# A change to a kernel

A Trainium2 kernel in Tile for eight cores. Each change is traced through the code before it is run; then its result is given, and at the end why.

## The inputs

From the reference program:

~~~python
kernel_name = 'mk_xattn_ffn_d1_seqx_r4_a95ef8'
~~~

The reference program's inputs, by name, type and shape, before any split over the cores:

~~~text
x: bfloat16 [8, 256, 512]
ctx_512: bfloat16 [8, 256, 128]
L0_ffn_gate_w: bfloat16 [512, 8]
L0_ffn_w_gate: bfloat16 [8, 512, 352]
L0_ffn_w_up: bfloat16 [8, 512, 352]
L0_ffn_w_down: bfloat16 [8, 352, 512]
L0_ffn_sw_gate: bfloat16 [512, 704]
L0_ffn_sw_up: bfloat16 [512, 704]
L0_ffn_sw_down: bfloat16 [704, 512]
~~~

## The kernel

This version passes the check below.

~~~python
import concourse.bass as bass
import concourse.tile as tile
from concourse import mybir
from concourse.masks import make_identity
from concourse.libnrt import PhysicalAddress
from concourse.replica_groups import get_dma_mask_from_physical, logical_to_physical_core_id
ACT = mybir.ActivationFunctionType
ALU = mybir.AluOpType
BF = mybir.dt.bfloat16
F32 = mybir.dt.float32
I32 = mybir.dt.int32
MESH = ("core_a", "core_b", "hbm")
def input_shard_spec():
    return {"x": (MESH, None, None), "ctx_512": (MESH, None, None)}
def route_to(arm, rank):
    first = arm.logical - arm.logical % 8
    phys = logical_to_physical_core_id(first + rank, arm.node_id_4)
    pa = PhysicalAddress.from_phys(phys)
    return pa.pnc, arm.pa.rid, get_dma_mask_from_physical(arm.pa.phys, phys)
def kernel(tc, ins, outs):
    nc = tc.nc
    x, ctx, out = ins["x"], ins["ctx_512"], outs[0]
    with (
        tc.sbuf_pool(name="wts", bufs=1) as wp,
        tc.sbuf_pool(name="const", bufs=1) as cp,
        tc.sbuf_pool(name="work", bufs=2) as sp,
        tc.sbuf_pool(name="hid", bufs=3) as hp,
        tc.psum_pool(name="ps_sc", bufs=2) as ps_sc,
        tc.psum_pool(name="ps_1", bufs=1) as ps_1,
        tc.psum_pool(name="ps_m", bufs=2) as ps_m,
    ):
        x_sb = cp.tile([128, 2, 512], BF, name="x_sb")
        nc.sync.dma_start(x_sb[:, 0, :], x[0, 0:128, :])
        ctx_sb = cp.tile([128, 2, 128], BF, name="ctx_sb")
        nc.scalar.dma_start(ctx_sb[:], ctx[0].rearrange("(n p) c -> p n c", p=128))
        nc.sync.dma_start(x_sb[:, 1, :], x[0, 128:256, :])
        gw = wp.tile([128, 4, 8], BF, name="gw")
        nc.scalar.dma_start(gw[:], ins["L0_ffn_gate_w"].rearrange("(k p) e -> p k e", p=128))
        wg_s = wp.tile([128, 4, 704], BF, name="wg_s")
        wu_s = wp.tile([128, 4, 704], BF, name="wu_s")
        wd_s = wp.tile([128, 6, 512], BF, name="wd_s")
        nc.sync.dma_start(wg_s[:], ins["L0_ffn_sw_gate"].rearrange("(k p) h -> p k h", p=128))
        nc.sync.dma_start(wu_s[:], ins["L0_ffn_sw_up"].rearrange("(k p) h -> p k h", p=128))
        nc.sync.dma_start(wd_s[:, 0:5, :], ins["L0_ffn_sw_down"][0:640, :].rearrange("(t p) d -> p t d", p=128))
        nc.sync.dma_start(wd_s[0:64, 5, :], ins["L0_ffn_sw_down"][640:704, :])
        wdn = ins["L0_ffn_w_down"].rearrange("e h d -> (e h) d")
        wg_r = wp.tile([128, 4, 2816], BF, name="wg_r")
        wu_r = wp.tile([128, 4, 2816], BF, name="wu_r")
        wd_r = wp.tile([128, 22, 512], BF, name="wd_r")
        for e in range(8):
            nc.sync.dma_start(wg_r[:, :, e * 352 : (e + 1) * 352], ins["L0_ffn_w_gate"][e].rearrange("(k p) h -> p k h", p=128))
            nc.sync.dma_start(wu_r[:, :, e * 352 : (e + 1) * 352], ins["L0_ffn_w_up"][e].rearrange("(k p) h -> p k h", p=128))
            a, b = (352 * e) // 128, (352 * (e + 1)) // 128
            nc.sync.dma_start(wd_r[:, a:b, :], wdn[a * 128 : b * 128, :].rearrange("(t p) d -> p t d", p=128))
        E_T = mybir.EngineType
        with tc.manual_schedule(engines={E_T.PE, E_T.Activation, E_T.DVE, E_T.Pool}):
            _body(tc, nc, out, x_sb, ctx_sb, gw, wg_s, wu_s, wd_s, wg_r, wu_r, wd_r, cp, sp, hp, ps_sc, ps_1, ps_m)
K2_MAX = 192.0
def _body(tc, nc, out, x_sb, ctx_sb, gw, wg_s, wu_s, wd_s, wg_r, wu_r, wd_r, cp, sp, hp, ps_sc, ps_1, ps_m):
    E_T = mybir.EngineType
    jm = cp.tile([128, 128], I32, name="jm")
    nc.gpsimd.iota(jm[:], pattern=[[1, 128]], base=0, channel_multiplier=-1)
    pidx = cp.tile([128, 1], I32, name="pidx")
    nc.gpsimd.iota(pidx[:], pattern=[[0, 1]], base=0, channel_multiplier=1)
    vaug = cp.tile([128, 2, 8, 17], BF, name="vaug")
    nc.gpsimd.memset(vaug[:], 1.0)
    mhalf = cp.tile([128, 1], F32, name="mhalf")
    nc.vector.memset(mhalf[:], -0.5)
    ones = cp.tile([128, 1], BF, name="ones")
    nc.vector.memset(ones[:], 1.0)
    ident = cp.tile([128, 128], BF, name="ident")
    nc.vector.tensor_scalar(ident[:], jm[:], 0, None, ALU.is_equal)
    podd = cp.tile([128, 1], I32, name="podd")
    nc.vector.tensor_scalar(podd[:], pidx[:], 4, 1, ALU.logical_shift_right, ALU.bitwise_and)
    msk = cp.tile([128, 2], F32, name="msk")
    nc.vector.tensor_copy(msk[:, 1:2], podd[:])
    nc.vector.tensor_scalar(msk[:, 0:1], msk[:, 1:2], -1.0, 1.0, ALU.mult, ALU.add)
    sq = cp.tile([128, 16, 16], F32, name="sq")
    nc.scalar.activation(sq[:].rearrange("p h d -> p (h d)"), ctx_sb[:].rearrange("p n c -> p (n c)"), ACT.Square)
    kT_ps = ps_m.tile([128, 2, 128], BF, name="kT_ps", tag="m")
    for tt in range(2):
        nc.tensor.transpose(kT_ps[:, tt, :], ctx_sb[:, tt, :], ident[:])
    kT = cp.tile([128, 2, 256], BF, name="kT")
    for p in range(2):
        nc.scalar.activation(kT[:, p, :], kT_ps[:].rearrange("p a b -> p (a b)"), ACT.Copy, scale=msk[:, p : p + 1])
    qs, qT = [None, None], [None, None]
    n_st = {}
    def stats(st):
        st6 = sp.tile([128, 6], F32, name="st6")
        nc.vector.bn_stats(st6[:], x_sb[:, st, :])
        mv = sp.tile([128, 2], F32, name="mv")
        nc.vector.bn_aggr(mv[:], st6[:])
        n_st[st] = (mv, rstd_of(mv))
    def rstd_of(mv):
        ve = sp.tile([128, 1], F32, name="ve")
        nc.vector.tensor_scalar(ve[:], mv[:, 1:2], 1e-5, None, ALU.add)
        rs = sp.tile([128, 1], F32, name="rs")
        nc.gpsimd.tensor_tensor(rs[:], ve[:], mhalf[:], ALU.pow)
        return rs
    def queries(st, before_evac=None):
        mv, rs = n_st[st]
        q = cp.tile([128, 4, 8, 16], BF, name=f"q{st}")
        nc.vector.tensor_scalar(
            q[:].rearrange("p g j d -> p j g d"), x_sb[:, st, :].rearrange("p (j g d) -> p j g d", j=8, g=4), mv[:, 0:1], rs[:], ALU.subtract, ALU.mult
        )
        qT_ps = ps_m.tile([128, 4, 128], BF, name="qT_ps", tag="m")
        for g in range(4):
            nc.tensor.transpose(qT_ps[:, g, :], q[:, g].rearrange("p j d -> p (j d)"), ident[:])
        if before_evac is not None:
            before_evac()
        t = cp.tile([128, 2, 512], BF, name=f"qT{st}")
        nc.vector.tensor_copy(t[:, 0, :], qT_ps[:].rearrange("p g s -> p (g s)"))
        nc.vector.tensor_copy(t[:, 1, :], t[:, 0, :])
        qs[st], qT[st] = q, t
    flag = cp.tile([1, 1], I32, name="flag")
    regs = []
    def check_keys():
        k2 = sp.tile([128, 16], F32, name="k2")
        nc.vector.reduce_sum(k2[:], sq[:], axis=mybir.AxisListType.X)
        big = sp.tile([128, 16], BF, name="big")
        nc.vector.tensor_scalar(big[:], k2[:], K2_MAX, None, ALU.is_le)
        big1 = sp.tile([128, 1], BF, name="big1")
        nc.vector.tensor_reduce(big1[:], big[:], axis=mybir.AxisListType.X, op=ALU.min)
        cnt = ps_1.tile([1, 1], F32, name="cnt", tag="y")
        nc.tensor.matmul(cnt[:], lhsT=big1[:], rhs=ones[:], start=True, stop=True)
        nc.scalar.activation(flag[:], cnt[:], ACT.Copy)
    def load_flag():
        regs.append(nc.values_load(flag[0:1, 0:1], engines=[E_T.PE, E_T.DVE], min_val=0, max_val=128))
    def shift_scores(st):
        with tc.If(regs[0] < 128, preferred_fallthrough_block=False):
            q, t = qs[st], qT[st]
            km = sp.tile([128, 2, 256], BF, name="km")
            on = sp.tile([128, 2], F32, name="on")
            oi = sp.tile([128, 1], I32, name="oi")
            for p in range(2):
                nc.vector.tensor_scalar(km[:, p, :], kT[:, p, :], msk[:, p : p + 1], None, ALU.mult)
                nc.vector.tensor_scalar(oi[:], pidx[:], 30, None, ALU.bitwise_and)
                nc.vector.tensor_scalar(on[:, p : p + 1], oi[:], 16 * (1 - p), None, ALU.is_equal)
                nc.vector.tensor_scalar(kT[:, p, :], km[:, p, :], on[:, p : p + 1], None, ALU.add)
            mx = sp.tile([128, 4, 4, 2], F32, name="mx")
            for r in range(4):
                for p in range(2):
                    sc = ps_sc.tile([128, 4, 256], F32, name="sc_t", tag="sc")
                    for g in range(4):
                        nc.tensor.matmul(
                            sc[:, g, :],
                            lhsT=t[32 * r : 32 * r + 32, 0, g * 128 : g * 128 + 128],
                            rhs=km[32 * r : 32 * r + 32, p, :],
                            start=True, stop=True, tile_position=(32 * r, 0),
                        )
                    nc.vector.reduce_max(mx[:, :, r, p : p + 1].rearrange("p g o -> p (g o)"), sc[:], axis=mybir.AxisListType.X)
            q2 = sp.tile([128, 4, 4, 2, 16], BF, name="q2")
            neg = sp.tile([128, 4, 4, 2], F32, name="neg")
            hi = sp.tile([128, 4, 4, 2], BF, name="hi")
            lo = sp.tile([128, 4, 4, 2], BF, name="lo")
            nc.vector.tensor_scalar(neg[:], mx[:], -1.0, None, ALU.mult)
            nc.vector.tensor_copy(hi[:], neg[:])
            nc.vector.tensor_tensor(lo[:], neg[:], hi[:], ALU.subtract)
            for p in range(2):
                nc.vector.tensor_copy(q2[:].rearrange("p g r q d -> p (g r q d)"), q[:].rearrange("p g j d -> p (g j d)"))
                nc.vector.tensor_copy(q2[:, :, :, 1 - p, 0], hi[:, :, :, p])
                nc.vector.tensor_copy(q2[:, :, :, 1 - p, 1], lo[:, :, :, p])
                qT2 = ps_m.tile([128, 4, 128], BF, name="qT2", tag="m")
                for g in range(4):
                    nc.tensor.transpose(qT2[:, g, :], q2[:, g].rearrange("p r q d -> p (r q d)"), ident[:])
                nc.vector.tensor_copy(t[:, p, :], qT2[:].rearrange("p g s -> p (g s)"))
    Es, x1s, s6s, xTs, cbs, mvs = {}, {}, {}, {}, {}, {}
    CH = [(rr, p, tt) for rr in range(2) for p in range(2) for tt in range(2)]
    def att_init(st):
        Es[st] = cp.tile([128, 2, 8, 4, 128], BF, name=f"E{st}")
        x1s[st] = cp.tile([128, 512], F32, name=f"x1_{st}")
        s6s[st] = cp.tile([128, 2, 6], F32, name=f"st6b{st}")
    def score_mm(st, c, r2, dst):
        rr, p, tt = CH[c]
        r = rr * 2 + r2
        nc.tensor.matmul(
            dst, lhsT=kT[32 * r : 32 * r + 32, p, tt * 128 : tt * 128 + 128], rhs=qT[st][32 * r : 32 * r + 32, p, :],
            start=True, stop=True, tile_position=(32 * r, 0),
        )
    def chunk(st, c):
        rr, p, tt = CH[c]
        Ev = Es[st][:].rearrange("p n (r q) g s -> p n r q (g s)", q=2)
        sc = ps_sc.tile([128, 2, 512], F32, name="sc", tag="sc")
        for r2 in range(2):
            score_mm(st, c, r2, sc[:, r2, :])
        nc.scalar.activation(Ev[:, tt, rr * 2 : rr * 2 + 2, p, :], sc[:], ACT.Exp, scale=0.25)
    def half_chunk(st, c, r2):
        rr, p, tt = CH[c]
        Ev = Es[st][:].rearrange("p n (r q) g s -> p n r q (g s)", q=2)
        sc = ps_1.tile([128, 512], F32, name="sch", tag="sch")
        score_mm(st, c, r2, sc[:])
        nc.scalar.activation(Ev[:, tt, rr * 2 + r2, p, :], sc[:], ACT.Exp, scale=0.25)
    pvs = {}
    def pv_mm(st, rr, p):
        if p == 0:
            pvs[st] = ps_m.tile([128, 16, 17], F32, name="pv", tag="m")
        pv = pvs[st]
        for j in (4 * rr + p, 4 * rr + 2 + p):
            for g in range(4):
                for tt in range(2):
                    nc.tensor.matmul(pv[:, (j % 4) * 4 + g, :], lhsT=Es[st][:, tt, j, g, :], rhs=vaug[:, tt, j, :], start=tt == 0, stop=tt == 1)
    def att_out(st, rr):
        pv = pvs[st]
        rec = sp.tile([128, 16, 1], F32, name="rec")
        nc.vector.reciprocal(rec[:], pv[:, :, 16:17])
        h = slice(rr * 256, rr * 256 + 256)
        at = sp.tile([128, 16, 16], F32, name="at")
        nc.vector.tensor_tensor(at[:], pv[:, :, 0:16], rec[:].broadcast_to([128, 16, 16]), ALU.mult)
        nc.vector.tensor_tensor(x1s[st][:, h], at[:].rearrange("p h d -> p (h d)"), x_sb[:, st, h], ALU.add)
        nc.vector.bn_stats(s6s[st][:, rr, :], x1s[st][:, h])
    def ln2(st):
        mv = sp.tile([128, 2], F32, name="mvb")
        nc.vector.bn_aggr(mv[:], s6s[st][:])
        mvs[st] = (mv, rstd_of(mv))
    def xt(st):
        mv, rs = mvs[st]
        xn = sp.tile([128, 512], BF, name="xn")
        xT_ps = ps_m.tile([128, 4, 128], BF, name="xT_ps", tag="m")
        xT = cp.tile([128, 4, 128], BF, name=f"xT{st}")
        for rr in range(2):
            h = slice(rr * 256, rr * 256 + 256)
            nc.vector.tensor_scalar(xn[:, h], x1s[st][:, h], mv[:, 0:1], rs[:], ALU.subtract, ALU.mult)
            for k in (2 * rr, 2 * rr + 1):
                nc.tensor.transpose(xT_ps[:, k, :], xn[:, k * 128 : (k + 1) * 128], ident[:])
        nc.vector.tensor_copy(xT[:], xT_ps[:])
        xTs[st] = xT
    combs = {}
    def route(st):
        xT = xTs[st]
        lg = ps_m.tile([128, 8], F32, name="lg", tag="m")
        for k in range(4):
            nc.tensor.matmul(lg[:], lhsT=xT[:, k, :], rhs=gw[:, k, :], start=k == 0, stop=k == 3)
        lgs = sp.tile([128, 8], F32, name="lgs")
        nc.vector.tensor_copy(lgs[:], lg[:])
        top = sp.tile([128, 8], F32, name="top")
        nc.vector.max(top[:], lgs[:])
        sh = sp.tile([128, 8], F32, name="sh")
        nc.vector.tensor_scalar(sh[:], lgs[:], top[:, 0:1], None, ALU.subtract)
        ex = sp.tile([128, 8], F32, name="ex")
        sm = sp.tile([128, 1], F32, name="sm")
        nc.scalar.activation(ex[:], sh[:], ACT.Exp, accum_out=sm[:])
        mk = sp.tile([128, 8], F32, name="mk")
        nc.vector.tensor_scalar(mk[:], lgs[:], top[:, 1:2], 0.5, ALU.is_ge, ALU.mult)
        rc = sp.tile([128, 1], F32, name="rc")
        nc.vector.reciprocal(rc[:], sm[:])
        comb = sp.tile([128, 8], BF, name="comb")
        nc.vector.scalar_tensor_tensor(comb[:], ex[:], rc[:], mk[:], ALU.mult, ALU.mult)
        combs[st] = comb
    def spread(st):
        comb = combs[st]
        cb = cp.tile([128, 8, 128], BF, name=f"cb{st}")
        for hf in range(2):
            cb_ps = ps_m.tile([128, 4, 128], F32, name="cb_ps", tag="m")
            for e in range(4):
                nc.tensor.matmul(cb_ps[:, e, :], lhsT=comb[:, hf * 4 + e : hf * 4 + e + 1].broadcast_to([128, 128]), rhs=ident[:], start=True, stop=True)
            nc.scalar.activation(cb[:, hf * 4 : hf * 4 + 4, :], cb_ps[:], ACT.Copy)
        cbs[st] = cb
    every = cp.tile([128, 8, 2, 512], BF, name="every")
    mine = cp.tile([128, 2, 512], BF, name="mine")
    size = lambda t: 64 if t == ("s", 5) else 128
    S_T, R_T = [("s", i) for i in range(6)], [("r", i) for i in range(22)]
    class Group:
        def __init__(self, st, tiles):
            self.st, self.tiles = st, tiles
        def up(self):
            st, grp, n = self.st, self.tiles, len(self.tiles)
            self.gu = gu = ps_sc.tile([128, 2, 4, 128], F32, name="gu", tag="sc")
            for w, (ws, wr) in enumerate(((wg_s, wg_r), (wu_s, wu_r))):
                for i, t in enumerate(grp):
                    src, m = (ws if t[0] == "s" else wr), size(t)
                    for k in range(4):
                        nc.tensor.matmul(gu[0:m, w, i, :], lhsT=src[:, k, t[1] * 128 : t[1] * 128 + m], rhs=xTs[st][:, k, :], start=k == 0, stop=k == 3)
        def act(self):
            st, grp, gu = self.st, self.tiles, self.gu
            th = hp.tile([128, 4, 128], F32, name="th")
            s1 = hp.tile([128, 4, 128], BF, name="s1")
            s2 = hp.tile([128, 4, 128], BF, name="s2")
            if st == 0:
                hh = hp.tile([128, 4, 128], BF, name="hh", bufs=4)
            else:
                hh = hp.tile([128, 4, 128], BF, name="hh1", bufs=9)
            self.hh = hh
            segs = []
            for i, t in enumerate(grp):
                key = (size(t), t[0])
                if segs and segs[-1][2] == key:
                    segs[-1][1] = i + 1
                else:
                    segs.append([i, i + 1, key])
            for a, b, (m, kind) in segs:
                nc.scalar.activation(th[0:m, a:b, :], gu[0:m, 0, a:b, :], ACT.Tanh, scale=0.5)
                nc.vector.scalar_tensor_tensor(s1[0:m, a:b, :], th[0:m, a:b, :], 1.0, gu[0:m, 0, a:b, :], ALU.add, ALU.mult)
                if kind == "s":
                    nc.vector.scalar_tensor_tensor(hh[0:m, a:b, :], s1[0:m, a:b, :], 0.5, gu[0:m, 1, a:b, :], ALU.mult, ALU.mult)
                else:
                    nc.vector.tensor_tensor(s2[0:m, a:b, :], s1[0:m, a:b, :], gu[0:m, 1, a:b, :], ALU.mult)
            rects = []
            for i, t in enumerate(grp):
                p0 = 0 if t[0] == "r" else 128
                while p0 < 128:
                    e = (t[1] * 128 + p0) // 352
                    p1 = min(128, (e + 1) * 352 - t[1] * 128, 64 if p0 == 32 else 128)
                    if rects and rects[-1][2:] == [0, 128, e] and (p0, p1) == (0, 128):
                        rects[-1][1] = i + 1
                    else:
                        rects.append([i, i + 1, p0, p1, e])
                    p0 = p1
            for a, b, p0, p1, e in rects:
                nc.vector.tensor_tensor(
                    hh[p0:p1, a:b, :], s2[p0:p1, a:b, :], cbs[st][p0:p1, e : e + 1, :].broadcast_to([p1 - p0, b - a, 128]), ALU.mult
                )
        def down(self, y, h, first, last):
            for i, t in enumerate(self.tiles):
                m = size(t)
                nc.tensor.matmul(
                    y, lhsT=self.hh[0:m, i, :], rhs=(wd_s if t[0] == "s" else wd_r)[0:m, t[1], h],
                    start=first and i == 0, stop=last and i == len(self.tiles) - 1,
                )
    def send(cc, n, st, h):
        for arm in tc.SwitchCoreId([E_T.Pool, E_T.SP]):
            rank = arm.logical % 8
            pid, rid, mask = route_to(arm, 0)
            cc.remote_dma(every[:, rank, st, h], mine[:, st, h], remote_sem=cc.sems[n], pid=pid, routing_id=rid, dma_engine_mask=mask)
            if rank == 0:
                first = arm.logical
                total = sum(
                    bin(get_dma_mask_from_physical(logical_to_physical_core_id(first + r, arm.node_id_4), arm.pa.phys)).count("1")
                    for r in range(8)
                )
                cc.wait_inc(cc.sems[n], total, acquire=[every[:, :, st, h]])
                w = h.stop - h.start
                nb = 4 if w == 512 else 8
                for b in range(0, 8, nb):
                    nc.sync.dma_start(
                        out[b : b + nb, st * 128 : st * 128 + 128, h].rearrange("b p d -> p b d"), every[:, b : b + nb, st, h]
                    )
    stats(0)
    check_keys()
    queries(0, load_flag)
    nc.gpsimd.tensor_copy(vaug[:, :, :, 0:16], ctx_sb[:].rearrange("p n (j d) -> p n j d", d=16))
    shift_scores(0)
    att_init(0)
    att_init(1)
    chunk(0, 0)
    chunk(0, 1)
    stats(1)
    chunk(0, 2)
    queries(1)
    shift_scores(1)
    chunk(0, 3)
    pv_mm(0, 0, 0)
    chunk(0, 4)
    chunk(0, 5)
    pv_mm(0, 0, 1)
    att_out(0, 0)
    chunk(0, 6)
    chunk(0, 7)
    pv_mm(0, 1, 0)
    chunk(1, 0)
    chunk(1, 1)
    pv_mm(0, 1, 1)
    att_out(0, 1)
    ln2(0)
    chunk(1, 2)
    chunk(1, 3)
    pv_mm(1, 0, 0)
    xt(0)
    pv_mm(1, 0, 1)
    g0 = [Group(0, (S_T + R_T)[i : i + 4]) for i in range(0, 28, 4)]
    t1 = R_T + S_T
    cuts = [0, 4, 8, 12, 16, 20, 24, 26, 28]
    g1 = [Group(1, t1[a:b]) for a, b in zip(cuts, cuts[1:])]
    ALL = slice(0, 512)
    with tc.collective(replica_groups=[list(range(8))], shared_outs=[every[:]], sems=3) as cc:
        y0 = ps_1.tile([128, 512], F32, name="y0", tag="y")
        def down0(i):
            g0[i].down(y0[:], ALL, i == 0, i == 6)
        g0[0].up()
        route(0)
        att_out(1, 0)
        g0[0].act()
        half_chunk(1, 4, 0)
        spread(0)
        g0[1].up()
        half_chunk(1, 4, 1)
        g0[1].act()
        down0(0)
        half_chunk(1, 5, 0)
        g0[2].up()
        half_chunk(1, 5, 1)
        g0[2].act()
        pv_mm(1, 1, 0)
        down0(1)
        half_chunk(1, 6, 0)
        g0[3].up()
        half_chunk(1, 6, 1)
        g0[3].act()
        half_chunk(1, 7, 0)
        down0(2)
        half_chunk(1, 7, 1)
        g0[4].up()
        pv_mm(1, 1, 1)
        att_out(1, 1)
        ln2(1)
        g0[4].act()
        down0(3)
        xt(1)
        g0[5].up()
        route(1)
        g0[5].act()
        down0(4)
        spread(1)
        g0[6].up()
        g0[6].act()
        down0(5)
        g1[0].up()
        g1[0].act()
        g1[1].up()
        down0(6)
        nc.vector.tensor_tensor(mine[:, 0, :], y0[:], x1s[0][:], ALU.add)
        g1[1].act()
        send(cc, 0, 0, ALL)
        A, B = slice(0, 256), slice(256, 512)
        ya = ps_1.tile([128, 512], F32, name="ya", tag="y")
        yb = ps_1.tile([128, 512], F32, name="yb", tag="sch")
        n = len(g1)
        def downa(i):
            g1[i].down(ya[:, 0:256], A, i == 0, i == n - 1)
        def downb(i):
            g1[i].down(yb[:, 0:256], B, i == 0, i == n - 1)
        for i in range(2, n):
            g1[i].up()
            g1[i].act()
            downa(i - 2)
        downa(n - 2)
        for i in range(0, 4):
            downb(i)
        downa(n - 1)
        nc.vector.tensor_tensor(mine[:, 1, A], ya[:, 0:256], x1s[1][:, A], ALU.add)
        send(cc, 1, 1, A)
        for i in range(4, n):
            downb(i)
        nc.vector.tensor_tensor(mine[:, 1, B], yb[:, 0:256], x1s[1][:, B], ALU.add)
        send(cc, 2, 1, B)
~~~

## The check

Each version is built for the chip and then run in the instruction-level simulator with its race detector on. The run must end, and the outputs must be finite and agree with the reference within bounds. A version can fail by a data race, a semaphore race, a deadlock, NaN or inf, wrong values, a read of memory that it has not written, or a refusal by the build. The simulator fills memory that was never written with NaN and refuses most reads of bytes that still belong to an earlier tile. Tile gives a tile its slot at its first write; tiles of one tag take their slots in the order in which the code first writes them, while other ready work may be reordered; a deadlock over slots is found when the kernel is built. The race detector takes semaphore waits and drains, with what follows from them, as order. Queue order serves between TensorE's matmuls and transposes, except in the row-tile case below; on another engine it does not order a compute instruction's write after an earlier compute instruction's read, whatever the distance. It also counts as data races, when nothing orders them, two engines on one PSUM bank and 32-partition quadrant, reads included; two matmuls from different row tiles of one tiling mode into one bank and quadrant; and two Pool instructions in which different Q7 cores both read or both write the same 16 partitions, the cores being counted from each operand's start partition. A wait on an engine's compute instruction covers its earlier compute instructions. Most reads of SBUF or PSUM bytes last written under another tensor's name are refused, padding included.

## Change 1, to the kernel above

~~~diff
--- before.py
+++ after.py
@@ -27,7 +27,7 @@
         tc.sbuf_pool(name="hid", bufs=3) as hp,
         tc.psum_pool(name="ps_sc", bufs=2) as ps_sc,
         tc.psum_pool(name="ps_1", bufs=1) as ps_1,
-        tc.psum_pool(name="ps_m", bufs=2) as ps_m,
+        tc.psum_pool(name="ps_m", bufs=1) as ps_m,
     ):
         x_sb = cp.tile([128, 2, 512], BF, name="x_sb")
         nc.sync.dma_start(x_sb[:, 0, :], x[0, 0:128, :])
@@ -35,7 +35,7 @@
         nc.scalar.dma_start(ctx_sb[:], ctx[0].rearrange("(n p) c -> p n c", p=128))
         nc.sync.dma_start(x_sb[:, 1, :], x[0, 128:256, :])
         gw = wp.tile([128, 4, 8], BF, name="gw")
-        nc.scalar.dma_start(gw[:], ins["L0_ffn_gate_w"].rearrange("(k p) e -> p k e", p=128))
+        nc.sync.dma_start(gw[:], ins["L0_ffn_gate_w"].rearrange("(k p) e -> p k e", p=128))
         wg_s = wp.tile([128, 4, 704], BF, name="wg_s")
         wu_s = wp.tile([128, 4, 704], BF, name="wu_s")
         wd_s = wp.tile([128, 6, 512], BF, name="wd_s")
@@ -66,6 +66,8 @@
     nc.gpsimd.memset(vaug[:], 1.0)
     mhalf = cp.tile([128, 1], F32, name="mhalf")
     nc.vector.memset(mhalf[:], -0.5)
+    junk = cp.tile([128, 512], BF, name="junk")
+    nc.vector.memset(junk[:], 0.0)
     ones = cp.tile([128, 1], BF, name="ones")
     nc.vector.memset(ones[:], 1.0)
     ident = cp.tile([128, 128], BF, name="ident")
@@ -75,60 +77,66 @@
     msk = cp.tile([128, 2], F32, name="msk")
     nc.vector.tensor_copy(msk[:, 1:2], podd[:])
     nc.vector.tensor_scalar(msk[:, 0:1], msk[:, 1:2], -1.0, 1.0, ALU.mult, ALU.add)
+    def warm(n):
+        w = ps_1.tile([128, 512], F32, name="warm", tag="y")
+        for _ in range(n):
+            nc.tensor.matmul(w[:], lhsT=ident[:], rhs=junk[:], start=True, stop=True)
+    warm(5)
     sq = cp.tile([128, 16, 16], F32, name="sq")
     nc.scalar.activation(sq[:].rearrange("p h d -> p (h d)"), ctx_sb[:].rearrange("p n c -> p (n c)"), ACT.Square)
-    kT_ps = ps_m.tile([128, 2, 128], BF, name="kT_ps", tag="m")
+    kT_ps = ps_1.tile([128, 2, 128], BF, name="kT_ps", tag="sch")
     for tt in range(2):
         nc.tensor.transpose(kT_ps[:, tt, :], ctx_sb[:, tt, :], ident[:])
     kT = cp.tile([128, 2, 256], BF, name="kT")
     for p in range(2):
         nc.scalar.activation(kT[:, p, :], kT_ps[:].rearrange("p a b -> p (a b)"), ACT.Copy, scale=msk[:, p : p + 1])
-    qs, qT = [None, None], [None, None]
+    qs, qT = {}, {}
     n_st = {}
+    def rstd_of(mv):
+        rs = sp.tile([128, 1], F32, name="rs")
+        ve = sp.tile([128, 1], F32, name="ve")
+        nc.vector.tensor_scalar(ve[:], mv[:, 1:2], 1e-5, None, ALU.add)
+        nc.gpsimd.tensor_tensor(rs[:], ve[:], mhalf[:], ALU.pow)
+        return rs
     def stats(st):
         st6 = sp.tile([128, 6], F32, name="st6")
         nc.vector.bn_stats(st6[:], x_sb[:, st, :])
         mv = sp.tile([128, 2], F32, name="mv")
         nc.vector.bn_aggr(mv[:], st6[:])
         n_st[st] = (mv, rstd_of(mv))
-    def rstd_of(mv):
-        ve = sp.tile([128, 1], F32, name="ve")
-        nc.vector.tensor_scalar(ve[:], mv[:, 1:2], 1e-5, None, ALU.add)
-        rs = sp.tile([128, 1], F32, name="rs")
-        nc.gpsimd.tensor_tensor(rs[:], ve[:], mhalf[:], ALU.pow)
-        return rs
-    def queries(st, before_evac=None):
+    def queries(st):
         mv, rs = n_st[st]
-        q = cp.tile([128, 4, 8, 16], BF, name=f"q{st}")
+        q = cp.tile([128, 2, 4, 8, 16], BF, name=f"q{st}")
         nc.vector.tensor_scalar(
-            q[:].rearrange("p g j d -> p j g d"), x_sb[:, st, :].rearrange("p (j g d) -> p j g d", j=8, g=4), mv[:, 0:1], rs[:], ALU.subtract, ALU.mult
+            q[:, 0].rearrange("p g j d -> p j g d"), x_sb[:, st, :].rearrange("p (j g d) -> p j g d", j=8, g=4), mv[:, 0:1], rs[:], ALU.subtract, ALU.mult
         )
+        nc.vector.tensor_copy(q[:, 1].rearrange("p g j d -> p (g j d)"), q[:, 0].rearrange("p g j d -> p (g j d)"))
+        qs[st] = q
+    def queries_t(st, p):
+        if p == 0:
+            qT[st] = cp.tile([128, 2, 512], BF, name=f"qT{st}")
         qT_ps = ps_m.tile([128, 4, 128], BF, name="qT_ps", tag="m")
         for g in range(4):
-            nc.tensor.transpose(qT_ps[:, g, :], q[:, g].rearrange("p j d -> p (j d)"), ident[:])
-        if before_evac is not None:
-            before_evac()
-        t = cp.tile([128, 2, 512], BF, name=f"qT{st}")
-        nc.vector.tensor_copy(t[:, 0, :], qT_ps[:].rearrange("p g s -> p (g s)"))
-        nc.vector.tensor_copy(t[:, 1, :], t[:, 0, :])
-        qs[st], qT[st] = q, t
-    flag = cp.tile([1, 1], I32, name="flag")
+            nc.tensor.transpose(qT_ps[:, g, :], qs[st][:, p, g].rearrange("p j d -> p (j d)"), ident[:])
+        nc.vector.tensor_copy(qT[st][:, p, :], qT_ps[:].rearrange("p g s -> p (g s)"))
+    flag = cp.tile([1, 16], F32, name="flag")
+    flag1 = cp.tile([1, 1], I32, name="flag1")
     regs = []
     def check_keys():
         k2 = sp.tile([128, 16], F32, name="k2")
         nc.vector.reduce_sum(k2[:], sq[:], axis=mybir.AxisListType.X)
-        big = sp.tile([128, 16], BF, name="big")
-        nc.vector.tensor_scalar(big[:], k2[:], K2_MAX, None, ALU.is_le)
-        big1 = sp.tile([128, 1], BF, name="big1")
-        nc.vector.tensor_reduce(big1[:], big[:], axis=mybir.AxisListType.X, op=ALU.min)
-        cnt = ps_1.tile([1, 1], F32, name="cnt", tag="y")
-        nc.tensor.matmul(cnt[:], lhsT=big1[:], rhs=ones[:], start=True, stop=True)
-        nc.scalar.activation(flag[:], cnt[:], ACT.Copy)
+        ok = sp.tile([128, 16], BF, name="ok")
+        nc.vector.tensor_scalar(ok[:], k2[:], K2_MAX, None, ALU.is_le)
+        ok1 = sp.tile([128, 1], BF, name="ok1")
+        nc.vector.tensor_reduce(ok1[:], ok[:], axis=mybir.AxisListType.X, op=ALU.min)
+        cnt = ps_1.tile([1, 1], F32, name="cnt", tag="sch")
+        nc.tensor.matmul(cnt[:], lhsT=ok1[:], rhs=ones[:], start=True, stop=True)
+        nc.scalar.activation(flag1[:], cnt[:], ACT.Copy)
     def load_flag():
-        regs.append(nc.values_load(flag[0:1, 0:1], engines=[E_T.PE, E_T.DVE], min_val=0, max_val=128))
+        regs.append(nc.values_load(flag1[0:1, 0:1], engines=[E_T.PE, E_T.DVE], min_val=0, max_val=128))
     def shift_scores(st):
         with tc.If(regs[0] < 128, preferred_fallthrough_block=False):
-            q, t = qs[st], qT[st]
+            q = qs[st]
             km = sp.tile([128, 2, 256], BF, name="km")
             on = sp.tile([128, 2], F32, name="on")
             oi = sp.tile([128, 1], I32, name="oi")
@@ -137,39 +145,35 @@
                 nc.vector.tensor_scalar(oi[:], pidx[:], 30, None, ALU.bitwise_and)
                 nc.vector.tensor_scalar(on[:, p : p + 1], oi[:], 16 * (1 - p), None, ALU.is_equal)
                 nc.vector.tensor_scalar(kT[:, p, :], km[:, p, :], on[:, p : p + 1], None, ALU.add)
-            mx = sp.tile([128, 4, 4, 2], F32, name="mx")
+            raw_ps = ps_m.tile([128, 4, 128], BF, name="raw_ps", tag="m")
+            for g in range(4):
+                nc.tensor.transpose(raw_ps[:, g, :], q[:, 0, g].rearrange("p j d -> p (j d)"), ident[:])
+            raw = sp.tile([128, 512], BF, name="raw")
+            nc.vector.tensor_copy(raw[:], raw_ps[:].rearrange("p g s -> p (g s)"))
+            neg = sp.tile([128, 4, 4, 2], F32, name="neg")
             for r in range(4):
                 for p in range(2):
                     sc = ps_sc.tile([128, 4, 256], F32, name="sc_t", tag="sc")
                     for g in range(4):
                         nc.tensor.matmul(
                             sc[:, g, :],
-                            lhsT=t[32 * r : 32 * r + 32, 0, g * 128 : g * 128 + 128],
+                            lhsT=raw[32 * r : 32 * r + 32, g * 128 : g * 128 + 128],
                             rhs=km[32 * r : 32 * r + 32, p, :],
                             start=True, stop=True, tile_position=(32 * r, 0),
                         )
-                    nc.vector.reduce_max(mx[:, :, r, p : p + 1].rearrange("p g o -> p (g o)"), sc[:], axis=mybir.AxisListType.X)
-            q2 = sp.tile([128, 4, 4, 2, 16], BF, name="q2")
-            neg = sp.tile([128, 4, 4, 2], F32, name="neg")
+                    nc.vector.reduce_max(neg[:, :, r, p : p + 1].rearrange("p g o -> p (g o)"), sc[:], axis=mybir.AxisListType.X, negate=True)
             hi = sp.tile([128, 4, 4, 2], BF, name="hi")
-            lo = sp.tile([128, 4, 4, 2], BF, name="lo")
-            nc.vector.tensor_scalar(neg[:], mx[:], -1.0, None, ALU.mult)
             nc.vector.tensor_copy(hi[:], neg[:])
-            nc.vector.tensor_tensor(lo[:], neg[:], hi[:], ALU.subtract)
             for p in range(2):
-                nc.vector.tensor_copy(q2[:].rearrange("p g r q d -> p (g r q d)"), q[:].rearrange("p g j d -> p (g j d)"))
-                nc.vector.tensor_copy(q2[:, :, :, 1 - p, 0], hi[:, :, :, p])
-                nc.vector.tensor_copy(q2[:, :, :, 1 - p, 1], lo[:, :, :, p])
-                qT2 = ps_m.tile([128, 4, 128], BF, name="qT2", tag="m")
-                for g in range(4):
-                    nc.tensor.transpose(qT2[:, g, :], q2[:, g].rearrange("p r q d -> p (r q d)"), ident[:])
-                nc.vector.tensor_copy(t[:, p, :], qT2[:].rearrange("p g s -> p (g s)"))
+                q5 = q[:, p].rearrange("p g (r q) d -> p g r q d", q=2)
+                nc.vector.tensor_copy(q5[:, :, :, 1 - p, 0], hi[:, :, :, p])
+                nc.vector.tensor_tensor(q5[:, :, :, 1 - p, 1], neg[:, :, :, p], hi[:, :, :, p], ALU.subtract)
     Es, x1s, s6s, xTs, cbs, mvs = {}, {}, {}, {}, {}, {}
     CH = [(rr, p, tt) for rr in range(2) for p in range(2) for tt in range(2)]
     def att_init(st):
         Es[st] = cp.tile([128, 2, 8, 4, 128], BF, name=f"E{st}")
         x1s[st] = cp.tile([128, 512], F32, name=f"x1_{st}")
-        s6s[st] = cp.tile([128, 2, 6], F32, name=f"st6b{st}")
+        s6s[st] = cp.tile([128, 4, 6], F32, name=f"st6b{st}")
     def score_mm(st, c, r2, dst):
         rr, p, tt = CH[c]
         r = rr * 2 + r2
@@ -177,19 +181,16 @@
             dst, lhsT=kT[32 * r : 32 * r + 32, p, tt * 128 : tt * 128 + 128], rhs=qT[st][32 * r : 32 * r + 32, p, :],
             start=True, stop=True, tile_position=(32 * r, 0),
         )
-    def chunk(st, c):
+    def chunk(st, c, alone=False):
         rr, p, tt = CH[c]
         Ev = Es[st][:].rearrange("p n (r q) g s -> p n r q (g s)", q=2)
-        sc = ps_sc.tile([128, 2, 512], F32, name="sc", tag="sc")
+        if alone:
+            sc = ps_1.tile([128, 2, 512], F32, name="sch", tag="sch")
+        else:
+            sc = ps_sc.tile([128, 2, 512], F32, name="sc", tag="sc")
         for r2 in range(2):
             score_mm(st, c, r2, sc[:, r2, :])
         nc.scalar.activation(Ev[:, tt, rr * 2 : rr * 2 + 2, p, :], sc[:], ACT.Exp, scale=0.25)
-    def half_chunk(st, c, r2):
-        rr, p, tt = CH[c]
-        Ev = Es[st][:].rearrange("p n (r q) g s -> p n r q (g s)", q=2)
-        sc = ps_1.tile([128, 512], F32, name="sch", tag="sch")
-        score_mm(st, c, r2, sc[:])
-        nc.scalar.activation(Ev[:, tt, rr * 2 + r2, p, :], sc[:], ACT.Exp, scale=0.25)
     pvs = {}
     def pv_mm(st, rr, p):
         if p == 0:
@@ -199,15 +200,16 @@
             for g in range(4):
                 for tt in range(2):
                     nc.tensor.matmul(pv[:, (j % 4) * 4 + g, :], lhsT=Es[st][:, tt, j, g, :], rhs=vaug[:, tt, j, :], start=tt == 0, stop=tt == 1)
-    def att_out(st, rr):
-        pv = pvs[st]
-        rec = sp.tile([128, 16, 1], F32, name="rec")
-        nc.vector.reciprocal(rec[:], pv[:, :, 16:17])
-        h = slice(rr * 256, rr * 256 + 256)
-        at = sp.tile([128, 16, 16], F32, name="at")
-        nc.vector.tensor_tensor(at[:], pv[:, :, 0:16], rec[:].broadcast_to([128, 16, 16]), ALU.mult)
-        nc.vector.tensor_tensor(x1s[st][:, h], at[:].rearrange("p h d -> p (h d)"), x_sb[:, st, h], ALU.add)
-        nc.vector.bn_stats(s6s[st][:, rr, :], x1s[st][:, h])
+    def att_out(st, rr, p):
+        pv = pvs[st][:].rearrange("s (r q g) d -> s r q g d", r=2, q=2)[:, :, p]
+        rec = sp.tile([128, 2, 4, 1], F32, name="rec")
+        nc.vector.reciprocal(rec[:], pv[:, :, :, 16:17])
+        at = sp.tile([128, 2, 4, 16], F32, name="at")
+        nc.vector.tensor_tensor(at[:], pv[:, :, :, 0:16], rec[:].broadcast_to([128, 2, 4, 16]), ALU.mult)
+        half = lambda t: t.rearrange("s (r q c) -> s r q c", r=4, q=2)[:, 2 * rr : 2 * rr + 2, p, :]
+        x1v = half(x1s[st][:])
+        nc.vector.tensor_tensor(x1v, at[:].rearrange("s r g d -> s r (g d)"), half(x_sb[:, st, :]), ALU.add)
+        nc.vector.bn_stats(s6s[st][:, rr * 2 + p, :], x1v)
     def ln2(st):
         mv = sp.tile([128, 2], F32, name="mvb")
         nc.vector.bn_aggr(mv[:], s6s[st][:])
@@ -222,7 +224,8 @@
             nc.vector.tensor_scalar(xn[:, h], x1s[st][:, h], mv[:, 0:1], rs[:], ALU.subtract, ALU.mult)
             for k in (2 * rr, 2 * rr + 1):
                 nc.tensor.transpose(xT_ps[:, k, :], xn[:, k * 128 : (k + 1) * 128], ident[:])
-        nc.vector.tensor_copy(xT[:], xT_ps[:])
+        for rr in range(2):
+            nc.vector.tensor_copy(xT[:, 2 * rr : 2 * rr + 2, :], xT_ps[:, 2 * rr : 2 * rr + 2, :])
         xTs[st] = xT
     combs = {}
     def route(st):
@@ -336,36 +339,46 @@
                     )
     stats(0)
     check_keys()
-    queries(0, load_flag)
+    queries(0)
+    load_flag()
+    warm(2)
+    shift_scores(0)
+    queries_t(0, 0)
     nc.gpsimd.tensor_copy(vaug[:, :, :, 0:16], ctx_sb[:].rearrange("p n (j d) -> p n j d", d=16))
-    shift_scores(0)
     att_init(0)
     att_init(1)
     chunk(0, 0)
     chunk(0, 1)
+    queries_t(0, 1)
     stats(1)
     chunk(0, 2)
+    chunk(0, 3)
     queries(1)
+    pv_mm(0, 0, 0)
+    att_out(0, 0, 0)
+    chunk(0, 4)
     shift_scores(1)
-    chunk(0, 3)
-    pv_mm(0, 0, 0)
-    chunk(0, 4)
     chunk(0, 5)
     pv_mm(0, 0, 1)
-    att_out(0, 0)
+    att_out(0, 0, 1)
     chunk(0, 6)
     chunk(0, 7)
     pv_mm(0, 1, 0)
+    att_out(0, 1, 0)
+    queries_t(1, 0)
     chunk(1, 0)
+    warm(2)
     chunk(1, 1)
     pv_mm(0, 1, 1)
-    att_out(0, 1)
+    att_out(0, 1, 1)
     ln2(0)
+    queries_t(1, 1)
     chunk(1, 2)
+    warm(3)
     chunk(1, 3)
-    pv_mm(1, 0, 0)
+    warm(3)
     xt(0)
-    pv_mm(1, 0, 1)
+    chunk(1, 4, True)
     g0 = [Group(0, (S_T + R_T)[i : i + 4]) for i in range(0, 28, 4)]
     t1 = R_T + S_T
     cuts = [0, 4, 8, 12, 16, 20, 24, 26, 28]
@@ -375,50 +388,49 @@
         y0 = ps_1.tile([128, 512], F32, name="y0", tag="y")
         def down0(i):
             g0[i].down(y0[:], ALL, i == 0, i == 6)
+        route(0)
         g0[0].up()
-        route(0)
-        att_out(1, 0)
         g0[0].act()
-        half_chunk(1, 4, 0)
+        pv_mm(1, 0, 0)
+        att_out(1, 0, 0)
+        pv_mm(1, 0, 1)
+        att_out(1, 0, 1)
+        chunk(1, 5, True)
         spread(0)
         g0[1].up()
-        half_chunk(1, 4, 1)
         g0[1].act()
+        chunk(1, 6, True)
+        g0[2].up()
+        g0[2].act()
+        chunk(1, 7, True)
         down0(0)
-        half_chunk(1, 5, 0)
-        g0[2].up()
-        half_chunk(1, 5, 1)
-        g0[2].act()
         pv_mm(1, 1, 0)
+        att_out(1, 1, 0)
+        g0[3].up()
+        g0[3].act()
         down0(1)
-        half_chunk(1, 6, 0)
-        g0[3].up()
-        half_chunk(1, 6, 1)
-        g0[3].act()
-        half_chunk(1, 7, 0)
+        pv_mm(1, 1, 1)
+        att_out(1, 1, 1)
+        ln2(1)
+        g0[4].up()
+        g0[4].act()
         down0(2)
-        half_chunk(1, 7, 1)
-        g0[4].up()
-        pv_mm(1, 1, 1)
-        att_out(1, 1)
-        ln2(1)
-        g0[4].act()
-        down0(3)
         xt(1)
         g0[5].up()
+        g0[5].act()
+        down0(3)
         route(1)
-        g0[5].act()
+        g0[6].up()
+        g0[6].act()
         down0(4)
         spread(1)
-        g0[6].up()
-        g0[6].act()
-        down0(5)
         g1[0].up()
         g1[0].act()
+        down0(5)
         g1[1].up()
+        g1[1].act()
         down0(6)
         nc.vector.tensor_tensor(mine[:, 0, :], y0[:], x1s[0][:], ALU.add)
-        g1[1].act()
         send(cc, 0, 0, ALL)
         A, B = slice(0, 256), slice(256, 512)
         ya = ps_1.tile([128, 512], F32, name="ya", tag="y")
~~~

### Trace

1. The hunks in order.
 - Pools: `ps_m` goes from bufs=2 to bufs=1.
 - The `gw` load moves from the scalar queue to the sync queue.
 - A `junk` tile is added, and `warm(n)` writes a `ps_1` tile under tag "y".
 - `kT_ps` moves from tag "m" to tag "sch".
 - `rstd_of` is reordered. `queries` now keeps a doubled `q`, and `queries_t(st, p)` takes a tag "m" tile per p.
 - `check_keys` puts `cnt` under "sch" and writes `flag1`; `flag` stays declared.
 - `shift_scores` takes `raw_ps` under "m", reduces with `negate=True`, and edits `q` in place.
 - `s6s` grows to four records. `chunk` gains `alone`, with a two-bank "sch" tile; `half_chunk` goes.
 - `att_out` works per (rr, p), and `xt` evacuates in two copies.
 - The top-level order and the order inside the collective are rewritten.

2. PSUM space. `ps_sc` holds two slots of [128, 2, 512] F32, 4096 bytes each, so 4 banks. `ps_1` holds "y" at 2048 bytes (1 bank) and "sch" at 4096 bytes (2 banks). `ps_m` holds one slot: `qT_ps` is 1024 bytes, `pv` is 16*17*4 = 1088, `cb_ps` is 2048, so 1 bank. The sum is 4+1+2+1 = 8 of 8 banks. It fits, and tag "m" really has only one slot.

3. `gw` on the sync queue. The load is still the only writer, and `route` reads it after Tile's wait. Nothing else depends on which queue issued it.

4. `warm`. `ident` and `junk` are both written by DVE before `warm(5)`. The output is 128 x 512 F32, one bank. No one reads it, so its release depends only on its own matmuls. The next "y" tile, another `warm` or `y0`, is written later on PE. `y0` is first written at `down0(0)`, after the last `warm(3)`. No cycle arises from tag "y".

5. Tag "sch". The order is `kT_ps`, `cnt`, four `chunk(1, 4..7, True)` tiles, `yb`. `kT_ps` is drained by the two ACT copies and `cnt` by the ACT copy to `flag1`. Each `chunk` tile is drained by its own Exp before the next one is written. None has a later accessor behind a successor's first write, so the tag is sound.

6. `flag1` and `flag`. `flag1` is written by `nc.scalar.activation(flag1[:], cnt[:], ACT.Copy)` and then loaded. `flag` is never written, but nothing reads it either.

7. `q` and `qT`. `queries` writes both `q[:, 0]` and `q[:, 1]` before `shift_scores` or `queries_t` reads them. `raw` is transposed from `q[:, 0]` before `q5` is edited. For p = 0 the edit touches the slots of parity 1, which `kT[:, 0, :]` pairs with the ones at `oi` = 16 and 17's masked form. This agrees with the former `1 - p` indexing, since `oi` masks out bit 0 and so covers lanes 0 and 1. Running `shift_scores(1)` later rewrites `kT` with the same values: `msk` zeroes the ones and they are added back.

8. `att_out`. `pv` is viewed as "(r q g)" with r=2, q=2, g=4, so p selects j%4 = p and 2+p, which are the two j values `pv_mm(st, rr, p)` writes. The x1 view takes 64-column blocks 2*rr and 2*rr+1 with parity p, which is j = 4*rr+p and 4*rr+2+p. The indices agree. `bn_stats` now takes a [128, 2, 64] input and a 6-wide output; the Trainium skill does not say whether two free dims are taken there, so a little doubt remains.

9. Now tag "m", with one slot. Does every tile finish before the next is first written on PE? The list at top level begins with `raw_ps` (inside the If of `shift_scores(0)`), then `qT_ps` from `queries_t(0, 0)`, then `qT_ps` from `queries_t(0, 1)`. Each is copied out by DVE before its successor. These close.

10. Next is `pv` for st=0, rr=0. `if p == 0: pvs[st] = ps_m.tile(...)` creates it, and `pv_mm(0, 0, 0)` first writes it and takes the slot. `att_out(0, 0, 0)` reads half of it. Then comes `chunk(0, 4)`, then `shift_scores(1)`, whose `nc.tensor.transpose(raw_ps[:, g, :], ...)` is the first write of a new "m" tile. Only afterwards come `chunk(0, 5)`, `pv_mm(0, 0, 1)` and `att_out(0, 0, 1)`, which write and read the same `pv`, because `pv = pvs[st]` is reused at p = 1.

11. So `raw_ps` waits for the release of `pv`, and that release waits for all of `pv`'s accessors, including the p = 1 matmuls and the reads of `att_out(0, 0, 1)`. Could PE run `pv_mm(0, 0, 1)` first? Its inputs, chunks 2 and 3, are ready. But `with tc.manual_schedule(engines={E_T.PE, ...})` wraps `_body` and names PE, which fixes PE's order as written; the If is also a discrete unit. The transposes stand ahead of the matmuls that must free their slot. That is a cycle.

12. Could the If be escaped at run time? Slots are handed out at build, so an untaken branch does not help. A second instance lies outside any If: `pv_mm(0, 1, 0)`, `att_out(0, 1, 0)`, then `queries_t(1, 0)` first writes a `qT_ps` under "m", and `pv_mm(0, 1, 1)` with `att_out(0, 1, 1)` come after it. The `pv` of rr = 1 holds the single slot, and the PE transposes again precede its last writers. With bufs=2 either would have found a slot; with one it cannot.

13. Further "m" uses. After `att_out(0, 1, 1)`, `queries_t(1, 1)` is drained, then `xt(0)`, then `route(0)`. `pv_mm(1, 0, 0)` and `pv_mm(1, 0, 1)` have only `att_out` between them. `spread(0)` follows, its two `cb_ps` tiles each drained by ACT. Between `pv_mm(1, 1, 0)` and `pv_mm(1, 1, 1)` stand `g0[3]` and `down0(1)`, which take "sc" and "y" only. These are sound.

14. `hh` with bufs=4: acts 0, 1 and 2 precede `down0(0)`, and at `g0[3].act()` three tiles are live. Later, each act is followed by one down. `gu` in "sc": each `up` is followed by its `act` before a third tile is needed. No further cycle.

15. Weighing. The slot cycle of step 10 is certain on every schedule that keeps PE's written order, and step 12 repeats it without a branch. It should be met at build. The only thing that could come earlier is a tracing refusal of the two-dim `bn_stats` input, which is much less likely. The forecast is a deadlock over the single "m" slot.

Verdict before the run: it deadlocks (chance of passing: 4 in 100).

### Result

The version deadlocked.

~~~text
concourse.bass_interp.DeadlockException: Deadlock detected!
Tile raw_ps_389 (needed by I-377, BassTileConditionalBlock from kernel.py::138) is waiting for a slot of tag 'm' of pool 'ps_m' (bufs=1); all of that tag's slots are held by pv_350.
If the tiles on a line above must be live at the same time, raise bufs= for their tag or give some of them another tag.
Core 0, ins I-452, InstMatmult from kernel.py::180 deadlocked waiting for instruction I-384, InstTensorScalarPtr from kernel.py::147 to complete in instruction I-452
Core 0, ins I-452, InstMatmult from kernel.py::180 deadlocked waiting for instruction I-440, InstMatmult from kernel.py::158 to start in instruction I-452
Core 0, ins I-452, InstMatmult from kernel.py::180 deadlocked waiting for instruction I-377, BassTileConditionalBlock from kernel.py::138 to start in instruction I-452
Core 0, ins I-453, InstMatmult from kernel.py::180 deadlocked waiting for instruction I-384, InstTensorScalarPtr from kernel.py::147 to complete in instruction I-453
Core 0, ins I-453, InstMatmult from kernel.py::180 deadlocked waiting for instruction I-452, InstMatmult from kernel.py::180 to start in instruction I-453
Core 0, ins I-453, InstMatmult from kernel.py::180 deadlocked waiting for instruction I-440, InstMatmult from kernel.py::158 to start in instruction I-453
Core 0, ins I-454, InstActivation from kernel.py::193 deadlocked waiting for instruction I-453, InstMatmult from kernel.py::180 to complete in instruction I-454
Core 0, ins I-454, InstActivation from kernel.py::193 deadlocked waiting for instruction I-452, InstMatmult from kernel.py::180 to complete in instruction I-454
Core 0, ins I-454, InstActivation from kernel.py::193 deadlocked waiting for instruction I-440, InstMatmult from kernel.py::158 to start in instruction I-454
Core 0, ins I-455, InstMatmult from kernel.py::202 deadlocked waiting for instruction I-453, InstMatmult 
~~~

## Trying a fix

Steps 10 and 11 found it: raw_ps_389, needed by conditional block I-377, waits for the single 'm' slot held by pv_350. Step 12's qT_ps repeats it. A second 'm' buffer would need nine banks, so both move to tag "sch", idle until chunk(1, 4, True).

~~~diff
--- before.py
+++ after.py
@@ -116,5 +116,5 @@
         if p == 0:
             qT[st] = cp.tile([128, 2, 512], BF, name=f"qT{st}")
-        qT_ps = ps_m.tile([128, 4, 128], BF, name="qT_ps", tag="m")
+        qT_ps = ps_1.tile([128, 4, 128], BF, name="qT_ps", tag="sch")
         for g in range(4):
             nc.tensor.transpose(qT_ps[:, g, :], qs[st][:, p, g].rearrange("p j d -> p (j d)"), ident[:])
@@ -146,5 +146,5 @@
                 nc.vector.tensor_scalar(on[:, p : p + 1], oi[:], 16 * (1 - p), None, ALU.is_equal)
                 nc.vector.tensor_scalar(kT[:, p, :], km[:, p, :], on[:, p : p + 1], None, ALU.add)
-            raw_ps = ps_m.tile([128, 4, 128], BF, name="raw_ps", tag="m")
+            raw_ps = ps_1.tile([128, 4, 128], BF, name="raw_ps", tag="sch")
             for g in range(4):
                 nc.tensor.transpose(raw_ps[:, g, :], q[:, 0, g].rearrange("p j d -> p (j d)"), ident[:])
~~~

No foreign "m" tile is now written between the two halves of any pv. Under "sch", every raw_ps and qT_ps is copied out by DVE before its successor, and all come before the first alone chunk. The total stays 4+1+2+1 = 8 banks. The remaining risk is a fault that the deadlock hid, chiefly the two-dimensional input of bn_stats or the in-place edit of q; both look sound. Chance of passing: 80 in 100.

The patched version passed the check.

The run confirms that moving `raw_ps` and `qT_ps` to "sch" cures the fault; neither hunk was tried alone, and the patched version was not run on a chip. "idle until chunk(1, 4, True)" is false: `kT_ps` and `cnt` use "sch" earlier, each copied out by ACT. The patch keeps `bufs=1` and gives up only independence between those transposes and the other "sch" tiles.

## Why change 1 failed

By Tile's description a tile's release depends on all its accessors, so a slot first written early stays held until the last of them. Before the change, tag "m" had `bufs=2`: while the `pv` of `pv_mm(1, 0, 0)` held one slot across `xt(0)` and `route(0)`, the other served their short-lived tiles. The change left one slot and put `shift_scores(1)` between `pv_mm(0, 0, 0)` and `pv_mm(0, 0, 1)`, so `raw_ps` waits for a release that needs matmuls standing behind its own transposes.

On a chip. The build stops while the instructions are being ordered, so no program exists and nothing reaches a chip.

The trace in hindsight. The forecast of a deadlock was right, and steps 10 and 11 decided it. Step 11 leaned on `manual_schedule` fixing PE's order, whose workings are not printed; the message fits it, since I-452 waits for I-377 to start. Step 12's second cycle follows from the printed order, was not reported separately, and is absent from the patched version, where `qT_ps` uses tag "sch". The `bn_stats` doubt of steps 8 and 15 is settled for the check: the repair leaves that line alone and the patched version passes.

To carry over. When a change lowers a tag's `bufs` to 1 or splits a tile's use into parts, list that tag's first writes and last accessors in code order. Where a first write would find every slot held, check that no accessor needed to free a slot must run after it, by a fixed engine order or by a dependency.
